# A change to a kernel

A Trainium2 kernel in raw Bass. Each change is traced through the code before it is run; then its result is given, and at the end why.

## The inputs

From the reference program:

~~~python
kernel_name = 'mk_decoder_preln_d1_seqx_r2_f2cef7'
~~~

The reference program's inputs, by name, type and shape:

~~~text
x: float32 [8, 224, 512]
ctx_1024: float32 [8, 750, 512]
mask_1x1xSxS2_fk0: float32 [1, 1, 224, 750]
L0_attn_qkv_w: float32 [1536, 512]
L0_attn_proj_w: float32 [512, 512]
L0_attn_proj_b: float32 [512]
L0_attn_curvature: float32 [1, 4, 1, 1]
L0_xattn_Wq: float32 [512, 512]
L0_xattn_bq: float32 [512]
L0_xattn_Wk: float32 [512, 512]
L0_xattn_bk: float32 [512]
L0_xattn_Wv: float32 [512, 512]
L0_xattn_bv: float32 [512]
L0_xattn_Wo: float32 [512, 512]
L0_xattn_bo: float32 [512]
L0_ffn_w_q: float32 [512, 2048]
L0_ffn_bn_gamma: float32 [2048]
L0_ffn_bn_beta: float32 [2048]
L0_ffn_keys: float32 [8, 128, 2, 128]
L0_ffn_down_embed: float32 [16384, 512]
L0_ffn_up_embed: float32 [16384, 512]
~~~

## The kernel

This version passes the check below. Parts that the changes do not touch are left out, as marked.

~~~python
from contextlib import ExitStack
import concourse.bass as bass
from concourse import mybir
F32 = mybir.dt.float32
U32 = mybir.dt.uint32
ALU = mybir.AluOpType
ACT = mybir.ActivationFunctionType
AX_X = mybir.AxisListType.X
B, S, D = 8, 224, 512
SC = 750
H, HD = 16, 32
N_SDPA, N_HYP, N_COS = 6, 4, 6
N_DOT = N_SDPA + N_COS
HEADS = (*range(N_SDPA), *range(N_SDPA + N_HYP, H), *range(N_SDPA, N_SDPA + N_HYP))
P = 128
KC = D // P
TT = 112
NT = S // TT
CT, NC = 125, SC // 125
# ... lines 20 to 22 left out
HYW = TT + S
LN_EPS = 1e-5
NEG = -3.0e38
SQRT_HD = float(HD) ** 0.5
def spread(ap, axis, n):
    ap = ap.unsqueeze(axis)
    shape = list(ap.shape)
    shape[axis] = n
    return ap.to_broadcast(shape)
class Steps:
    def __init__(self, sem, per):
        self.sem, self.per = sem, per
    def at(self, b, n):
        return b * self.per + n
def self_units():
    return ([(t, h) for t in range(NT) for h in range(N_DOT)]
            + [(t, h) for t in range(NT) for h in range(N_DOT, H)])
UNITS = self_units()
N_SDOT = NT * N_DOT
SELF_QUADS = [UNITS[u][:1] + (UNITS[u][1] // 4,) for u in range(0, NU, 4)]
NQ = NU // 4
TURNS = [0]
for turn_tile, _ in SELF_QUADS:
    TURNS.append(TURNS[-1] + turn_tile + 1)
QKV_ORDER = (0, 1, 3, 4, 2, 5)
N_NORM = N_COS + N_HYP
AHEAD_TILES = (B - 1) * S // P // 2 * 2
EDGE = (B - 1) * S - AHEAD_TILES * P
NRING, NLAST, NSELF = 6, 8, 12
ROOT_AT, LN_AT = 0, 4
RECIP_AT = {10: 0, 12: 1, 14: 2, 18: 4, 20: 3, 22: 5}
LAST_ROUND = N_SDOT // 4
FRONT_PE = {(0, 1): [("qkv_half", 0)], (0, 3): [("qkv_rest", 0), ("qkv", 1)], (1, 1): [("qkv", 2)], (2, 0): [("qkv", 3)],
            (3, 0): [("qkv", 4)], (3, 2): [("keys", 0)], (4, 0): [("qkv", 5)], (4, 2): [("keys", 1)], (5, 0): [("keys", 2)],
            (5, 1): [("turn_qk", 0)], (5, 2): [("turn_qk", 1)], (5, 3): [("turn_qk", 2)], (6, 0): [("keys", 3)],
            (6, 1): [("turn_qk", 3)], (6, 2): [("turn_qk", 4)], (6, 3): [("turn_qk", 5)], (7, 0): [("keys", 4)],
            (7, 3): [("keys", 5)]}
FRONT_DVE = {(1, 0): [("rotate", 0)], (1, 3): [("rotate", 1)], (1, 4): [("add_squares", 0), ("rotate", 2)],
             (2, 3): [("add_squares", 1), ("rotate", 3)], (2, 4): [("add_squares", 2)],
             (3, 3): [("add_squares", 3), ("close_sums", 0)], (4, 3): [("factors", 0)],
             (4, 4): [("scale_qk", 0), ("scale_qk", 1)], (5, 3): [("scale_qk", 2), ("scale_qk", 3)],
             (5, 4): [("keys_turned", 0)], (6, 4): [("keys_turned", 1)]}
FRONT_ACT = {(3, 0): ("values", 0), (3, 2): ("keys_out", 0), (4, 0): ("values", 1), (4, 2): ("keys_out", 1),
             (5, 0): ("keys_out", 2), (5, 1): ("turned", 0), (5, 3): ("turned", 2), (6, 0): ("keys_out", 3),
# ... lines 67 to 72 stand in the diff
            return ctx.enter_context(nc.sbuf_tensor(name, shape, dt))
        def sem(name):
            return ctx.enter_context(nc.semaphore(name))
        def steps(name, per):
            return Steps(sem(name), per)
        acc_flat = acc[:].rearrange("p n d -> p (n d)")
        xn_flat = xn_all[:].rearrange("p n d -> p (n d)")
        xt_flat = xn_t[:].rearrange("p c n -> p (c n)")
        w_qkv = acc_flat[:, 0:3 * KC * D].rearrange("p (c n) -> p c n", c=KC)
        x_in = acc_flat[0:TT, 3 * KC * D:3 * KC * D + NT * D].rearrange("p (t d) -> p t d", t=NT)
        w_proj, w_q, w_k = (xn_flat[:, i * KC * D:(i + 1) * KC * D].rearrange("p (c n) -> p c n", c=KC) for i in range(3))
        v_s = xn_flat[0:TT, 3 * KC * D:3 * KC * D + NT * D].rearrange("p (t d) -> p t d", t=NT)
        ctx_t = xt_flat[:, 0:KC * SC].rearrange("p (c n) -> p c n", c=KC)
        qk = xt_flat[0:TT, KC * SC:KC * SC + 2 * NT * (D + P)].rearrange("p (r n) -> p r n", r=2 * NT)
        rot_at = KC * SC + 2 * NT * (D + P)
        rot = xt_flat[0:TT, rot_at:rot_at + 3 * D].rearrange("p (i d) -> p i d", i=3)
        keys_t = w_in[:].rearrange("p (c n) -> p c n", c=KC + 1)
        w_v = sb("w_v", [P, KC, D])
        w_o = sb("w_o", [P, KC, D])
        proj_b = sb("proj_b", [P, D])
        bv = sb("bv", [P, D])
        bo = sb("bo", [P, D])
        bq = sb("bq", [P, KC])
        bk = sb("bk", [P, KC])
        rot_cos = sb("rot_cos", [TT, NT, HD])
        rot_sin = sb("rot_sin", [TT, NT, HD])
        curv = sb("curv", [P, N_HYP])
        mask = sb("mask", [TT, NT, SC])
        mask_bias = sb("mask_bias", [TT, NT, SC])
        ident = sb("ident", [P, P])
        causal = sb("causal", [TT, S])
        minus_half = sb("minus_half", [TT, NT])
        half = sb("half", [TT, 2 * NT * N_NORM])
        neg_curv = sb("neg_curv", [P, N_HYP])
        inv_curv = sb("inv_curv", [P, N_HYP])
        root_inv_curv = sb("root_inv_curv", [P, N_HYP])
        ones = sb("ones", [TT, 1])
        norm_add = sb("norm_add", [TT, N_NORM])
        factor = sb("factor", [TT, 2 * NT, H])
        k_t = sb("k_t", [P, KC, SC])
        v_c = sb("v_c", [CT, NC, D])
        x_b = sb("x_b", [TT, NT, D])
        x_n = sb("x_n", [TT, NT, D])
        act_t = sb("act_t", [P, KC, S])
# ... lines 117 to 127 left out
        x2_n = flat[:, 0:NT * D].rearrange("p (t d) -> p t d", t=NT)
# ... lines 129 to 132 left out
        squares = rot[:, 0:2, N_SDPA * HD:D]
# ... lines 134 to 141 left out
        x1 = sb("x1", [TT, NT, D])
# ... lines 143 to 204 left out
        v_done = steps("v_done", NC)
        v_ready = steps("v_ready", NC)
# ... lines 207 to 246 left out
        last = B - 1
# ... lines 248 to 270 left out
        def _(sp):
            def weight(dst, src, loaded):
                sp.dma_start(dst[:], src.rearrange("(c p) n -> p c n", p=P)).then_inc(loaded, 16)
            def next_inputs(b):
# ... lines 275 to 277 left out
                sp.wait_ge(v_done.sem, v_done.at(b, NC))
# ... lines 279 to 286 left out
            def experts_in():
# ... lines 288 to 300 left out
                for half in range(2):
                    first_w = a["ffn_wq"].rearrange("(c p) (f n) -> f p c n", p=P, n=P)[bass.ds(half * HF, 1)]
                    sp.dma_start(w_in[:, half * KC * P:(half + 1) * KC * P].rearrange("p (c n) -> p c n", c=KC),
                                 first_w.rearrange("o p c n -> (o p) c n")).then_inc(first_w_in, 16)
                for half in range(2):
                    first_k = a["keys_t"].rearrange("p (f n) -> f p n", n=NK)[bass.ds(half * HF, 1)]
# ... lines 307 to 316 left out
            for part in range(3):
                cols = slice(part * D, (part + 1) * D)
# ... lines 319 to 338 left out
        def _(pe):
# ... lines 340 to 346 left out
            def qkv(b, n, part=None):
# ... lines 348 to 359 left out
                for kc in {None: range(KC), 0: range(KC // 2), 1: range(KC // 2, KC)}[part]:
                    mm = nc.tensor.matmul(rows_bank(b, n)[0:TT, :], act_t[:, kc, t * TT:(t + 1) * TT],
                                          w_qkv[:, kc, third * D:(third + 1) * D],
# ... lines 363 to 389 left out
            def turn_qk(b, g):
# ... lines 391 to 401 left out
                for c in range(KC if r < 2 else 2):
                    src = qk[:, 2 * t + r, c * P:(c + 1) * P] if r < 2 else qk[:, 2 * t + c, D:D + P]
                    mm = nc.tensor.transpose(qk_bank(b, g)[:, c * TT:(c + 1) * TT], src, ident[0:TT, 0:TT])
                mm.then_inc(qk_tr.sem, 1)
            def front(b, q, place):
                if b is None:
                    return
                for stage, part in FRONT_PE.get((q, place), ()):
# ... lines 410 to 419 left out
            def hyp_scores(b, t):
# ... lines 421 to 423 left out
                for c in (KC - 1, KC):
                    for hh in range(N_HYP):
                        rows = head_rows_of(hh)
                        mm = nc.tensor.matmul(bank[hh][0:TT, 0:nk], q_s[rows, c, t * TT:(t + 1) * TT],
                                              keys_t[rows, c, 0:nk], start=(c == KC - 1), stop=(c == KC))
# ... lines 429 to 441 left out
            def values_group(b, j, prev, parts=range(KC)):
                if parts[0] == 0:
                    if j == 0:
                        pe.wait_ge(k_ready.sem, k_ready.at(b, 7))
                    elif j == 1 and prev is not None:
                        pe.wait_ge(x2_ready.sem, x2_ready.at(prev, NT))
                    else:
                        pe.wait_ge(v_ready.sem, v_ready.at(b, j))
                for kc in parts:
                    mm = nc.tensor.matmul(ps_y[0:CT, :], ctx_t[:, kc, j * CT:(j + 1) * CT], w_v[:, kc, :],
                                          start=(kc == 0), stop=(kc == KC - 1))
                if parts[-1] == KC - 1:
                    mm.then_inc(v_done.sem, 1)
# ... lines 455 to 463 left out
            def self_scores(b, s):
# ... lines 465 to 470 left out
                for i in range(4):
                    rows = head_rows_of(i)
                    mm = nc.tensor.matmul(bank[i][0:TT, 0:nk], q_s[rows, c, t * TT:(t + 1) * TT],
                                          keys_t[rows, c, 0:nk], start=True, stop=True)
# ... lines 475 to 492 left out
                else:
                    pe.wait_ge(k_ready.sem, k_ready.at(b, 2 * KC))
                for j in range(t + 1):
                    for i in range(4):
                        h = 4 * c + i
                        mm = nc.tensor.matmul(out_rows(i), v_s[:, j, h * HD:(h + 1) * HD],
                                              prob_s[:, s % 2, j, i, :], start=(j == 0), stop=(j == t))
                mm.then_inc(pv_done.sem, 1)
            def cross_scores(b, q, part):
                t, c = q % NT, q // NT
                if part == 1 or q >= 1:
                    pe.wait_ge(cs_masked.sem, cs_masked.at(b, 4 * q + 2 * part))
                for i in range(4):
                    rows = head_rows_of(i)
                    mm = nc.tensor.matmul(bank[i][0:TT, 0:HC], q_t[rows, c, t * TT:(t + 1) * TT],
                                          k_t[rows, c, part * HC:(part + 1) * HC], start=True, stop=True)
                mm.then_inc(cs_done.sem, 1)
            def cross_turn(b, u):
                pe.wait_ge(cp_ready.sem, cp_ready.at(b, u + 1))
                for i in range(2):
                    n = 2 * u + i
                    out = turn_bank[turn_place(n)]
                    if turn_place(n) == 2 and n % 8 == 2:
                        pe.wait_ge(co_ready.sem, co_ready.at(b, u // 4))
                    elif u >= 1:
                        pe.wait_ge(cpt_ready.sem, cpt_ready.at(b, turn_before(n) + 1))
                    for j in range(3):
                        o = (3 * i + j) * CT
                        mm = nc.tensor.transpose(out[0:CT, j * TT:(j + 1) * TT], cross_rows(b, u, 1)[:, 0, o:o + CT],
                                                 ident[0:TT, 0:TT])
                    mm.then_inc(cp_tr.sem, 1)
            def cross_weigh(b, q):
                if q >= 1:
                    pe.wait_ge(co_ready.sem, co_ready.at(b, q))
                else:
                    pe.wait_ge(so_ready.sem, so_ready.at(b, NQ))
                for j in range(NC):
                    if j % 3 == 0:
                        pe.wait_ge(cpt_ready.sem, cpt_ready.at(b, 8 * q + 6 + j // 3 + 1))
                    for i in range(4):
                        h = q // NT * 4 + i
                        mm = nc.tensor.matmul(out_rows(i), v_c[:, j, h * HD:(h + 1) * HD],
                                              prob_t[0:CT, i, j * TT:(j + 1) * TT], start=(j == 0),
                                              stop=(j == NC - 1))
# ... lines 537 to 544 stand in the diff
                    values_group(b, s - 2, prev)
                elif s == NC + 1:
                    keys_group(b, 7)
            def middle(b, prev):
                pe.wait_ge(q_turned.sem, q_turned.at(b, 2 * NT))
                pe.wait_ge(k_turned.sem, k_turned.at(b, NT))
                if prev is not None:
                    pe.wait_ge(k_ready.sem, k_ready.at(b, 6))
                    pe.wait_ge(cs_masked.sem, cs_masked.at(prev, NU))
                hyp_scores(b, 0)
                if prev is not None:
                    cross_weigh(prev, NQ - 2)
                else:
                    keys_group(b, START_KEYS + 1)
                hyp_scores(b, 1)
                if prev is not None:
                    for u in (NU - 4, NU - 3):
                        cross_turn(prev, u)
                else:
                    keys_group(b, START_KEYS + 2)
                self_scores(b, 0)
                keys_group(b, 6 if prev is not None else 7)
                if prev is not None:
                    for u in (NU - 2, NU - 1):
                        cross_turn(prev, u)
                    cross_weigh(prev, NQ - 1)
                self_scores(b, 1)
                values_group(b, 0, prev)
                if prev is not None:
                    spread_sums(prev, 1)
                for s in range(1, NQ + 2):
                    if 2 <= s < N_SDOT // 4:
                        self_scores(b, s)
                    fill(b, s, prev)
                    if 1 <= s <= NQ:
                        if s == 1 and prev is not None:
                            pe.wait_ge(act_ready.sem, act_ready.at(prev, 3 * NT))
                        self_turn(b, s - 1)
                    if s == NQ + 1:
                        spread_sums(b, 0)
                    if s >= 2:
                        self_weigh(b, s - 2, prev)
                for t in range(NT):
                    if t == 1:
# ... lines 589 to 592 left out
                values_group(b, NC - 1, prev, range(KC - 1))
# ... lines 594 to 599 left out
                values_group(b, NC - 1, prev, range(KC - 1, KC))
# ... lines 601 to 606 left out
            def turn_edge():
                pe.wait_ge(xn_edge_in, 16)
                pe.wait_ge(v_ready.sem, v_ready.at(last, NC))
# ... lines 610 to 695 left out
            def first_front():
                for n, j in enumerate(QKV_ORDER):
# ... lines 698 to 726 left out
        def _(dve):
# ... lines 728 to 773 left out
            def factors(b):
                dve.wait_ge(norms_ready.sem, norms_ready.at(b, 1))
                nc.vector.tensor_scalar(sums[:, :, 0:N_COS], norms[:, :, 0:N_COS], 1e-12, None, ALU.max)
                times = qk[:, :, D:].rearrange("p r (h d) -> p r h d", d=HD)
# ... lines 778 to 785 left out
            def scale_qk(b, r):
                view = qk[:, r, 0:D].rearrange("p (h d) -> p h d", h=H)
# ... lines 788 to 794 left out
            def front(b, q, place):
                if b is None:
                    return
                for stage, part in FRONT_DVE.get((q, place), ()):
# ... lines 799 to 813 left out
            def values_out(b, j):
                dve.wait_ge(v_done.sem, v_done.at(b, j + 1))
                nc.vector.tensor_tensor(v_c[:, j, :], ps_y[0:CT, :], bv[0:CT, :], ALU.add)\
                    .then_inc(v_ready.sem, 1)
# ... lines 818 to 832 left out
                                            spread_out(b, k, t)[:, 0:KC * TT].rearrange("p (c n) -> p c n", c=KC),
                                            ALU.mult)\
                        .then_inc(act_ready.sem, 1)
            def residual_2(b, t):
                if t == 0:
                    dve.wait_ge(x1b_ready.sem, x1b_ready.at(b, 1))
                dve.wait_ge(proj_done.sem, proj_done.at(b, NT + t + 1))
                nc.vector.tensor_tensor(x2[:, t, :], cross_bank(b, t)[0:TT, :], x_b[:, t, :], ALU.add)\
                    .then_inc(x2_ready.sem, 1)
            def output_stats(b, tiles=range(NT)):
                for t in tiles:
                    nc.vector.bn_stats(stats[:, t, :], x2[:, t, :])
                nc.vector.drain()
                for t in tiles:
                    nc.vector.bn_aggr(mean_var[:, t, :], stats[:, t, :])
                nc.vector.drain()
                cols = slice(tiles[0], tiles[-1] + 1)
                nc.vector.tensor_scalar(var_eps[:, cols], mean_var[:, cols, 1], LN_EPS, None, ALU.add)\
                    .then_inc(x2_var_ready.sem, 1)
            def output_normed(b, tiles=range(NT)):
                dve.wait_ge(x2_rstd_ready.sem, x2_rstd_ready.at(b, 1 + tiles[0]))
                for t in tiles:
                    nc.vector.tensor_scalar(x2_n[:, t, :], x2[:, t, :], mean_var[:, t, 0:1], rstd[:, t:t + 1],
                                            ALU.subtract, ALU.mult).then_inc(x2n_ready.sem, 1)
            def hyp_arg(b, g):
                t, hh = g // N_HYP, g % N_HYP
                nk = (t + 1) * TT
                dve.wait_ge(hyp_done.sem, hyp_done.at(b, t + 1))
                nc.vector.tensor_scalar(hyp_part(arg, t, hh), by_tile(bank[hh][0:TT, 0:nk]),
                                        neg_curv[0:TT, hh:hh + 1], 1.0 + 1e-7, ALU.mult, ALU.max)\
                    .then_inc(arg_ready.sem, 1)
            def shift(b, u):
                t, h = UNITS[u]
                nk = (t + 1) * TT
                if u < N_SDOT:
                    dve.wait_ge(s_done.sem, s_done.at(b, u // 4 + 1))
                    src = by_tile(bank[u % 4][0:TT, 0:nk])
                else:
                    src = hyp_part(hyp, t, h - N_DOT)
                if u >= NSELF:
                    dve.wait_ge(p_tr.sem, p_tr.at(b, TURNS[(u - NSELF) // 4 + 1]))
                dve.sem_inc(passed_dve, 1)
                nc.vector.tensor_tensor_reduce(by_tile(rows_s[:, u % NSELF, 0:nk]), src,
                                               by_tile(causal_of(t)), -1.0, 3.4e38,
# ... lines 877 to 884 stand in the diff
                    values_out(b, s - 2)
                if s == 3 and prev is not None:
                    output_stats(prev)
                if s == NC and prev is not None:
                    output_normed(prev)
            def middle(b, prev):
                if prev is not None:
                    shifted(prev, NU - 4)
                for g in range(N_HYP):
                    hyp_arg(b, g)
                if prev is not None:
                    shifted(prev, NU - 3)
                for g in range(N_HYP, N_HYP * NT):
                    hyp_arg(b, g)
                if prev is not None:
                    for u in (NU - 2, NU - 1):
                        shifted(prev, u)
                for u in range(4):
                    shift(b, u)
                dve.wait_ge(arg1_ready.sem, arg1_ready.at(b, 1))
                nc.vector.scalar_tensor_tensor(hyp, arg, -1.0, hyp, ALU.add, ALU.mult)\
                    .then_inc(hyp_sq_ready.sem, 1)
                if prev is not None:
                    inverses(prev, 1)
                for u in range(4, 8):
                    shift(b, u)
                values_out(b, 0)
                if prev is not None:
                    outputs(prev, 1)
                for s in range(1, NQ + 1):
                    for u in range(max(4 * s, 8), 4 * s + 4) if s < LAST_ROUND else range(4 * s, NU) if s == LAST_ROUND else ():
                        if u in RECIP_AT:
                            i = RECIP_AT[u]
                            if i == 0:
                                dve.wait_ge(hyp_scaled.sem, hyp_scaled.at(b, 1))
                            part = hyp[:, i // 2, (i % 2) * 2 * TT:(i % 2 + 1) * 2 * TT]
                            nc.vector.reciprocal(part, part)
                            nc.vector.drain()
                        shift(b, u)
                    fill(b, s, prev)
                inverses(b, 0)
                outputs(b, 0)
            def tail(b):
# ... lines 928 to 940 left out
                values_out(b, NC - 1)
# ... lines 942 to 1237 left out
        def _(pool):
# ... lines 1239 to 1261 left out
            def front(b):
                root(b, 0, slice(0, NT))
                for r in range(2 * NT):
                    pool.wait_ge(rot_parts.sem, rot_parts.at(b, r + 1))
                    nc.gpsimd.tensor_tensor(qk[:, r, 0:D], rot_a[:, r % 2, :], rot_b, ALU.add)\
                        .then_inc(rot_ready.sem, 1)
                    pool.wait_ge(rot_ready.sem, rot_ready.at(b, r + 1))
                    heads = qk[:, r, N_SDPA * HD:D]
# ... lines 1270 to 1304 left out
HF = 8
KD = 128
NK = 128
TOP = 8
NF = 2 * HF
TOK = B * S
NTF = TOK // P
# ... lines 1312 to 1315 left out
RING = 6
HU = TOP // 2
SPT = TOP // HU
NV = NTF * SPT
ND = TOP // HU
# ... lines 1321 to 1323 left out
PIECE_AT = {n0: i for i, (n0, n1) in enumerate(PIECES)}
def build_experts(nc, a, out, x2_dram, x2n_dram, acc, xn_all, xn_t, w_in, keys, gamma, beta, stats, ps_q, ps_m, ps_out, ident):
    with ExitStack() as ctx:
# ... lines 1327 to 1330 left out
        rows = sb("rows", [P, RING, HU, 2 * D])
# ... lines 1332 to 1338 left out
        q_t = sb("q_t", [P, TOK])
        best = sb("best", [P, 2, NTF, TOP])
        best_at = sb("best_at", [P, 2, NTF, TOP], U32)
        best_at_f = sb("best_at_f", [P, 2, NTF, TOP])
        top = sb("top", [P, NTF, TOP])
        at = sb("at", [P, NTF, TOP], U32)
        at_xy = sb("at_xy", [P, 2, PICK], U32)
        at_f = sb("at_f", [P, 2, PICK])
        chosen = sb("chosen", [P, 2, PICK])
        eight = sb("eight", [P, TOP])
        soft = sb("soft", [P, NTF, TOP])
        soft_sum = sb("soft_sum", [P, NTF])
        idx_next = sb("idx_next", [P, PICK], U32)
        gate_next = sb("gate_next", [P, PICK])
        idx = sb("idx", [P, PICK], U32)
        gate = sb("gate", [P, PICK])
        hidden = sb("hidden", [P, 2, HU])
        active = sb("active", [P, 2, HU])
        weight = sb("weight", [P, 2, HU])
        diag = sb("diag", [P, TOP, P])
        x2_in = sem("x2_in")
        ident_made = sem("ident_made")
        iota_ready = sem("iota_ready")
        w_loaded = [sem(f"w_loaded{s}") for s in range(2)]
        q_done = sem("q_done")
        bn_var = sem("bn_var")
        bn_std = sem("bn_std")
        affine_ready = sem("affine_ready")
        q_ready = sem("q_ready")
        sims_made = sem("sims_made")
        searched = sem("searched")
        soft_in = sem("soft_in")
        soft_out = sem("soft_out")
        idx_ready = sem("idx_ready")
        idx_here = sem("idx_here")
        rows_in = [sem(f"rows_in{g}") for g in range(RING)]
        rows_used = sem("rows_used")
        hidden_ready = sem("hidden_ready")
        active_ready = sem("active_ready")
        weight_ready = sem("weight_ready")
        diag_ready = sem("diag_ready")
        acc_done = sem("acc_done")
        out_stored = sem("out_stored")
        passed_dve = sem("passed_dve")
# ... lines 1383 to 1390 stand in the diff
            return ps_q[c]
        def sims_out(head, half, g):
            if head == 0 and half == 0:
                return ps_q[g // 2][:, (g % 2) * TPB * NK:(g % 2 + 1) * TPB * NK]
            return ps_m[g % 2][:, 0:TPB * NK]
        def sims_needed(head, half, g):
            if head == 0 and half == 0:
                return min(g // 2 * 2 + 2, NG)
            return NG * nth(head, half) + g + 1
        FIRST_SEARCHES = [(half, g) for n0, n1 in PIECES for half in range(2) for g in range(n0 // TPB, n1 // TPB)]
        def first_searched(half, g):
            return FIRST_SEARCHES.index((half, g)) + 1
        def piece_of(n0, n1):
            n = n1 - n0
            pair = q_t[:, 0:n * TOP * TOP].rearrange("p (t x y) -> p t x y", x=TOP, y=TOP)
            match = q_t[:, 0:2 * n * TOP * TOP].rearrange("p (s t k j) -> p s t k j", s=2, k=TOP, j=TOP)
            return pair, match
        def group(g):
            return range(g * TPB, min(NTF, (g + 1) * TPB))
        assert NTF % TPB == 0
        PE_STEPS = {k: [] for k in range(40)}
        DVE_STEPS = {k: [] for k in range(40)}
        for half, (p0, m0) in enumerate(((0, 12), (12, 23))):
            for i in range(2 * QC):
                PE_STEPS[p0 + i].append(("project", half, i))
            for c in range(QC):
                DVE_STEPS[p0 + 2 * c + 3].append(("count", half, c))
            DVE_STEPS[p0 + 10].append(("affine", half, 0))
            for g in range(NG):
                PE_STEPS[m0 + g].append(("match", half, g))
                DVE_STEPS[m0 + g + 2].append(("search", half, g))
        for k, part in ((32, 0), (33, 1), (34, 2), (35, 3)):
            DVE_STEPS[k].append(("pairs", 0, part))
        for k, part in ((36, 0), (36, 1), (37, 2), (38, 3), (39, 4)):
            DVE_STEPS[k].append(("choice", 0, part))
# ... lines 1426 to 1432 stand in the diff
                    2: [("search", 1, 3), ("search", 1, 4)], 3: [("search", 1, 5), ("search", 1, 6)],
                    4: [("pairs", 0, 0), ("pairs", 0, 1)], 5: [("pairs", 0, 2), ("pairs", 0, 3)],
                    6: [("choice", 0, 0), ("choice", 0, 1)], 7: [("choice", 0, 2), ("choice", 0, 3), ("choice", 0, 4)]}
        REST_ACT = {5: [("soften", 0, 0)]}
# ... lines 1437 to 1455 stand in the diff
            for h in range(HF):
                for v in range(NV):
                    def step():
                        for head, k in steps_in(h, v):
                            steps(head, k)
                    unit(h, v // SPT, v % SPT, step)
            finish()
        block = ctx.enter_context(nc.Block())
        @block.sync
        def _(sp):
            w_v = a["ffn_wq"].rearrange("(c p) (f n) -> f p c n", p=P, n=KD)
            k_v = a["keys_t"].rearrange("p (f n) -> f p n", n=NK)
            def block_in(head, half):
                f = head + half * HF
                src = w_v[bass.ds(f, 1)].rearrange("o p c n -> (o p) c n")
                sp.dma_start(w_q[:, half], src).then_inc(w_loaded[half], 16)
                src = k_v[bass.ds(f, 1)].rearrange("o p n -> (o p) n")
                sp.dma_start(keys[:, half], src).then_inc(w_loaded[half], 16)
            for dst, src in ((xn_all, x2n_dram), (acc, x2_dram)):
                sp.dma_start(dst[:, AHEAD_TILES:NTF, :], src.rearrange("(n p) d -> p n d", p=P)[:, AHEAD_TILES:NTF, :])\
                    .then_inc(x2_in, 16)
            for h in range(HF - 1):
                for half in range(2):
                    sp.wait_ge(sims_made, NG * nth(h, half) + NG)
                    block_in(h + 1, half)
            for t in range(NTF):
                sp.wait_ge(acc_done, NTF * (HF - 1) + t + 1 + 2)
                sp.dma_start(out.rearrange("b s d -> (b s) d")[t * P:(t + 1) * P, :], acc[:, t, :])\
                    .then_inc(out_stored, 16)
            sp.wait_ge(out_stored, 16 * NTF)
        @block.gpsimd
        def _(pool):
            nc.gpsimd.memset(ident[:], 0.0).then_inc(ident_made, 1)
            pool.wait_ge(ident_made, 1)
            nc.gpsimd.affine_select(out=ident[:], in_=ident[:], compare_op=ALU.not_equal, fill=1.0, base=0,
                                    pattern=[[-1, P]], channel_multiplier=1).then_inc(ident_made, 1)
            nc.gpsimd.iota(eight[:], [[1, TOP]], channel_multiplier=0, allow_small_or_imprecise_dtypes=True)\
                .then_inc(iota_ready, 1)
            table = a["experts"]
            for h in range(HF):
                for v in range(NV):
                    if h == 0 and v % SPT == 0 and v // SPT in PIECE_AT:
                        pool.wait_ge(idx_ready, PIECE_AT[v // SPT] + 1)
                        pool.sem_inc(passed_pool, 1)
                    if h >= 1 and v == 0:
                        pool.wait_ge(idx_ready, h + len(PIECES))
                        pool.sem_inc(passed_pool, 1)
                    if h >= 1 and v % (NV // 2) == 0:
# ... lines 1504 to 1518 stand in the diff
                n, c, part = nth(head, half), i // 2, i % 2
                if i == 0 and head >= 1:
                    pe.wait_ge(w_loaded[half], 32 * head)
                if part == 0:
                    if n == 2:
                        pe.wait_ge(searched, first_searched(0, min(2 * c + 1, NG - 1)))
                    elif n >= 3:
                        pe.wait_ge(q_ready, QC * (n - 1) + c + 1)
                for kc in (2 * part, 2 * part + 1):
                    mm = nc.tensor.matmul(q_bank(head, half, c)[:, 0:QN], w_q[:, half, kc, :], xn_t[:, kc, c * QN:(c + 1) * QN],
                                          start=(kc == 0), stop=(kc == KC - 1))
                if part == 1:
                    mm.then_inc(q_done, 1)
            def match_keys(head, half, g):
                n = nth(head, half)
                last_c = min(QC, -(-P * TPB * (g + 1) // QN))
                pe.wait_ge(q_ready, QC * n + (QC if n == 0 else max(2, last_c) if n == 1 else last_c))
                if n == 1 and g >= 2:
                    pe.wait_ge(searched, first_searched(1, g - 2))
                elif n >= 2:
                    pe.wait_ge(searched, NG * n + g - 1)
                for i in group(g):
                    mm = nc.tensor.matmul(sims_out(head, half, g)[:, (i % TPB) * NK:(i % TPB + 1) * NK],
                                          q_t[:, i * P:(i + 1) * P], keys[:, half, :], start=True, stop=True)
                mm.then_inc(sims_made, 1)
            def steps(head, k):
                for stage, half, part in steps_of(PE_STEPS, REST_PE, head, k):
# ... lines 1546 to 1557 stand in the diff
            def first_head():
                for i in range(2, 2 * QC):
                    project(0, 1, i)
                for g in range(NG):
                    match_keys(0, 0, g)
                for g in range(REST[0] // TPB):
                    match_keys(0, 1, g)
            pe.sem_inc(rows_used, 2 * RING)
            pe.sem_inc(q_done, QC + 1)
            first_head()
            run_heads(steps, unit, lambda: None)
        @block.vector
        def _(dve):
            def count(head, half, c):
                dve.wait_ge(q_done, QC * nth(head, half) + c + 1)
                nc.vector.bn_stats(stats[:, c, :], q_bank(head, half, c)[:, 0:QN])
                if c == QC - 1:
                    nc.vector.drain()
                    nc.vector.bn_aggr(mean_var[:], stats[:].rearrange("p c n -> p (c n)"))
                    nc.vector.drain()
                    nc.vector.tensor_scalar(var_eps[:], mean_var[:, 1:2], BN_EPS, None, ALU.add).then_inc(bn_var, 1)
            def affine(head, half):
                f = head + half * HF
                dve.wait_ge(bn_std, nth(head, half) + 1)
                nc.vector.reciprocal(rstd[:], std[:])
                nc.vector.drain()
                nc.vector.tensor_tensor(scale[:], rstd[:], gamma[:, bass.ds(f, 1)], ALU.mult)
                nc.vector.drain()
                nc.vector.tensor_tensor(shift[:], mean_var[:, 0:1], scale[:], ALU.mult)
                nc.vector.drain()
                nc.vector.tensor_tensor(shift[:], beta[:, bass.ds(f, 1)], shift[:], ALU.subtract)\
                    .then_inc(affine_ready, 1)
            def search(head, half, g):
                dve.wait_ge(sims_made, sims_needed(head, half, g))
                dve.sem_inc(passed_dve, 1)
                def sims(i):
                    return sims_out(head, half, g)[:, (i % TPB) * NK:(i % TPB + 1) * NK]
                for i in group(g):
                    nc.vector.max(best[:, half, i, :], sims(i))
                nc.vector.drain()
                for i in group(g):
                    last = nc.vector.max_index(best_at[:, half, i, :], best[:, half, i, :], sims(i))
                last.then_inc(searched, 1)
            def pairs(head, part, n0=0, n1=NTF):
# ... lines 1602 to 1628 left out
                    for s in range(2):
                        nc.vector.tensor_tensor(match[:, s].rearrange("p t k j -> p (t k) j"),
                                                spread(at_f[:, s, picks], 2, TOP),
                                                spread(eight[:], 1, (n1 - n0) * TOP), ALU.is_equal)
                elif part == 2:
                    for s in range(2):
                        nc.vector.tensor_tensor(match[:, s], match[:, s], spread(best_at_f[:, s, n0:n1], 2, TOP),
                                                ALU.mult)
                elif part == 3:
                    for s in range(2):
                        nc.vector.tensor_reduce(chosen[:, s, picks], match[:, s].rearrange("p t k j -> p (t k) j"),
                                                AX_X, ALU.add)
                else:
                    picked, gates = (idx, gate) if head == 0 else (idx_next, gate_next)
                    nc.vector.scalar_tensor_tensor(picked[:, picks], chosen[:, 0, picks], float(NK),
                                                   chosen[:, 1, picks], ALU.mult, ALU.add).then_inc(idx_ready, 1)
                    dve.wait_ge(soft_out, PIECE_AT[n0] + 1 if head == 0 else head + len(PIECES))
                    nc.vector.tensor_reduce(soft_sum[:, n0:n1], soft[:, n0:n1], AX_X, ALU.add)
                    nc.vector.drain()
                    nc.vector.reciprocal(soft_sum[:, n0:n1], soft_sum[:, n0:n1])
                    nc.vector.drain()
                    nc.vector.tensor_tensor(gates[:, picks].rearrange("p (t k) -> p t k", k=TOP), soft[:, n0:n1],
                                            spread(soft_sum[:, n0:n1], 2, TOP), ALU.mult)
            def steps(head, k):
                n0, n1 = REST if head == 0 else (0, NTF)
                for stage, half, part in steps_of(DVE_STEPS, REST_DVE, head, k):
                    if stage == "count":
                        count(head, half, part)
                    elif stage == "affine":
                        affine(head, half)
                    elif stage == "search":
                        search(head, half, part)
                    elif stage == "pairs":
                        pairs(head, part, n0, n1)
                    else:
                        choice(head, part, n0, n1)
            def add_rows(h, t):
                if h < 0:
                    return
                dve.wait_ge(rows_used, 2 * (NV * h + SPT * (t + 1) + RING))
                nc.vector.tensor_tensor(acc[:, t, :], acc[:, t, :], ps_out[t % 2][:], ALU.add).then_inc(acc_done, 1)
            def unit(h, t, s, step):
                v = SPT * t + s
# ... lines 1672 to 1680 stand in the diff
                if v == 0 and h >= 1:
                    nc.vector.drain()
                    nc.vector.tensor_copy(gate[:], gate_next[:])
                    nc.vector.drain()
                if s == 0:
                    add_rows(*two_before(h, t))
                step()
                dve.wait_ge(active_ready, NV * h + v + 1)
                nc.vector.tensor_tensor(weight[:, b, :], active[:, b, :], gate[:, HU * v:HU * (v + 1)], ALU.mult)\
                    .then_inc(weight_ready, 1)
            def add_last():
                for t in (NTF - 2, NTF - 1):
                    add_rows(HF - 1, t)
            def first_head():
                count(0, 0, QC - 1)
                affine(0, 0)
                for c in range(QC):
                    count(0, 1, c)
                affine(0, 1)
                dve.wait_ge(iota_ready, 1)
                for n0, n1 in PIECES[:-1]:
                    for half in range(2):
                        for g in range(n0 // TPB, n1 // TPB):
                            search(0, half, g)
                    for part in range(4):
                        pairs(0, part, n0, n1)
                    for part in range(5):
                        choice(0, part, n0, n1)
                nc.vector.drain()
            dve.sem_inc(acc_done, 2)
            first_head()
            run_heads(steps, unit, add_last)
        @block.scalar
        def _(act):
            def root(head, half):
                act.wait_ge(bn_var, nth(head, half) + 1)
                nc.scalar.activation(std[:], var_eps[:], ACT.Sqrt).then_inc(bn_std, 1)
            def affine(head, half):
                n = nth(head, half)
                act.wait_ge(affine_ready, n + 1)
                for c in range(QC):
                    if n >= 1:
                        act.wait_ge(sims_made, NG * (n - 1) + min(NG, -(-QN * (c + 1) // (P * TPB))))
# ... lines 1724 to 1736 left out
            def unit(h, t, s, step):
                v = SPT * t + s
                b = v % 2
                act.wait_ge(hidden_ready, NV * h + v + 1)
                nc.scalar.activation(active[:, b, :], hidden[:, b, :], ACT.Gelu_apprx_tanh).then_inc(active_ready, 1)
                act.wait_ge(weight_ready, NV * h + v + 1)
                act.wait_ge(rows_used, 2 * (NV * h + v - ND + 1 + RING))
                for k in range(HU):
                    nc.scalar.activation(diag[:, HU * (v % ND) + k, :], ident[:], ACT.Copy, scale=weight[:, b, k:k + 1])\
# ... lines 1746 to 1755 left out
def build(nc, a, out):
    x2_dram = nc.dram_tensor("x2_dram", [TOK, D], F32, kind="Internal").ap()
    x2n_dram = nc.dram_tensor("x2n_dram", [TOK, D], F32, kind="Internal").ap()
    with ExitStack() as ctx:
        def sb(name, shape):
            return ctx.enter_context(nc.sbuf_tensor(name, shape, F32))
        acc = sb("acc", [P, NTF, D])
        xn_all = sb("xn_all", [P, NTF, D])
# ... lines 1764 to 1780 left out
def kernel(**inputs):
# ... lines 1782 to 1785 left out
    rows = np.concatenate([np.arange(h * HD, (h + 1) * HD) for h in HEADS])
    qkv = inputs["L0_attn_qkv_w"].reshape(3, D, D)[:, rows, :].reshape(3 * D, D)
# ... lines 1788 to 1791 left out
    arrays = {
# ... lines 1793 to 1796 left out
        "w_proj_t": inputs["L0_attn_proj_w"][:, rows].T,
# ... lines 1798 to 1813 left out
    out = nc.dram_tensor("out_0", (B, S, D), mb.dt.float32, kind="ExternalOutput").ap()
    build(nc, aps, out)
    return run(nc, [{"in_" + k: v for k, v in arrays.items()}], core_ids=[0]).results[0]["out_0"]
~~~

## The check

Each version is built for the chip and then run in the instruction-level simulator with its race detector on. The run must end, and the outputs must be finite and agree with the reference within bounds. A version can fail by a data race, a semaphore race, a deadlock, NaN or inf, wrong values, a read of memory that it has not written, or a refusal by the build. The simulator fills memory that was never written with NaN and refuses most reads of bytes that still belong to an earlier tile. The race detector takes semaphore waits and drains, with what follows from them, as order. Queue order serves between TensorE's matmuls and transposes, except in the row-tile case below; on another engine it does not order a compute instruction's write after an earlier compute instruction's read, whatever the distance. It also counts as data races, when nothing orders them, two engines on one PSUM bank and 32-partition quadrant, reads included; two matmuls from different row tiles of one tiling mode into one bank and quadrant; and two Pool instructions in which different Q7 cores both read or both write the same 16 partitions, the cores being counted from each operand's start partition. A wait on an engine's compute instruction covers its earlier compute instructions. Most reads of SBUF or PSUM bytes last written under another tensor's name are refused, padding included.

## Change 1, to the kernel above

~~~diff
--- before.py
+++ after.py
@@ -67,6 +67,7 @@
              (6, 1): ("turned", 3), (6, 3): ("turned", 5), (7, 0): ("keys_out", 4), (7, 3): ("keys_out", 5)}
 FRONT_FIRST = ((5, 0), (6, 0))
 START_KEYS = 4
+START_VALUES = {1: 1, 3: 2, 5: 3, 7: 4}
 def build_attention(nc, a, x2_dram, x2n_dram, acc, xn_all, xn_t, w_in, keys, gamma, beta, q_stats, ps_s, ps_t, ps_o, ps_y):
     with ExitStack() as ctx:
         def sb(name, shape, dt=F32):
@@ -537,8 +538,8 @@
                 mm.then_inc(cpv_done.sem, 1)
             def fill(b, s, prev):
                 if prev is None:
-                    if s < NC - 1:
-                        values_group(b, s, prev)
+                    if s in START_VALUES:
+                        values_group(b, START_VALUES[s], prev)
                 elif s in (1, 2):
                     cross_out(prev, s - 1)
                 elif 3 <= s < NC + 1:
@@ -877,8 +878,8 @@
                                                ALU.add, ALU.min, neg_max[:, u:u + 1]).then_inc(s_shifted.sem, 1)
             def fill(b, s, prev):
                 if prev is None:
-                    if s < NC - 1:
-                        values_out(b, s)
+                    if s in START_VALUES:
+                        values_out(b, START_VALUES[s])
                 elif s in (1, 2):
                     residual_2(prev, s - 1)
                 elif 3 <= s < NC + 1:
@@ -1383,8 +1384,8 @@
         passed_pool = sem("passed_pool")
         def nth(head, half):
             return 2 * head + half
-        def uses(slot):
-            return (NV - 1 - slot) // RING + 1
+        def turn(h, v):
+            return divmod(NV * h + v, RING)
         def q_bank(head, half, c):
             if head == 0 and half == 1:
                 return (ps_m[0], ps_m[1], ps_out[0], ps_out[1])[c]
@@ -1426,7 +1427,8 @@
         ACT_STEPS = {9: [("root", 0, 0)], 10: [("affine", 0, 0)], 21: [("root", 1, 0)], 22: [("affine", 1, 0)],
                      35: [("soften", 0, 0)]}
         N_STEPS = 40
-        LAST_AT = 20
+        LEAD = 20
+        AHEAD = 0
         REST = PIECES[-1]
         REST_PE = {0: [("match", 1, 3), ("match", 1, 4)], 3: [("match", 1, 5), ("match", 1, 6)]}
         REST_DVE = {0: [("search", 0, 3), ("search", 0, 4)], 1: [("search", 0, 5), ("search", 0, 6)],
@@ -1437,19 +1439,22 @@
         FIRST_REST = ((0,), (1,), (2,), (3,), (4, 5), (6, 7))
         def steps_of(table, rest, head, k):
             return (rest if head == 0 else table).get(k, ())
-        START_AT = 1
-        def unit_of(head, k):
-            if head == 1:
-                return START_AT + k // 2
-            return NV * (head - 1) - (NV - LAST_AT) + 1 + k * NV // N_STEPS
-        DEAL = {}
-        for v, found in enumerate(FIRST_REST):
-            DEAL[v] = [(0, k) for k in found]
-        for head in range(1, HF):
-            for k in range(N_STEPS):
-                DEAL.setdefault(unit_of(head, k), []).append((head, k))
+        FIRST_TURNS = [0, *(min(N_STEPS, 2 * max(0, v - 1) if v < 6 else 10 + (30 * (v - 5) + 16) // 17) for v in range(NV))]
+        SECOND_TURNS = [0, 1, 2, 3, 4, 5, 6, 7, 8, 10, 12, 13, 14, 15, 16, 17, 18, 20]
+        SECOND_AT = NV - len(SECOND_TURNS) + 1
         def steps_in(h, v):
-            return DEAL.get(NV * h + v, ())
+            if h == 0:
+                found = [(0, k) for k in (FIRST_REST[v] if v < len(FIRST_REST) else ())]
+                found += [(1, k) for k in range(FIRST_TURNS[v], FIRST_TURNS[v + 1])]
+                if v >= SECOND_AT:
+                    found += [(2, k) for k in range(SECOND_TURNS[v - SECOND_AT], SECOND_TURNS[v - SECOND_AT + 1])]
+                return found
+            found = []
+            if h + 1 < HF and v + LEAD < N_STEPS:
+                found.append((h + 1, v + LEAD))
+            if h + 2 < HF and v >= NV - LEAD:
+                found.append((h + 2, v - NV + LEAD))
+            return found
         def two_before(h, t):
             return (h, t - 2) if t >= 2 else (h - 1, NTF - 2 + t)
         def run_heads(steps, unit, finish):
@@ -1504,15 +1509,15 @@
                         part = slice(v // (NV // 2) * PICK // 2, (v // (NV // 2) + 1) * PICK // 2)
                         nc.gpsimd.tensor_copy(idx[:, part], idx_next[:, part]).then_inc(idx_here, 1)
                         pool.wait_ge(idx_here, 2 * (h - 1) + v // (NV // 2) + 1)
-                    last = v - RING if v >= RING else v + (NV - 1 - v) // RING * RING - NV
+                    slot = turn(h, v)[1]
                     for k in range(HU):
                         if k % 2 == 0:
-                            pool.wait_ge(rows_used, 2 * (NV * h + last + RING) + k // 2 + 1)
+                            pool.wait_ge(rows_used, 2 * (NV * h + v) + k // 2 + 1)
                             pool.sem_inc(passed_pool, 1)
                         e = v * HU + k
-                        pool.indirect_dma_start(rows[:, v % RING, k, :], None, table[:, :],
+                        pool.indirect_dma_start(rows[:, slot, k, :], None, table[:, :],
                                                 bass.IndirectOffsetOnAxis(ap=idx[:, e:e + 1], axis=0))\
-                            .then_inc(rows_in[v % RING], 16)
+                            .then_inc(rows_in[slot], 16)
         @block.tensor
         def _(pe):
             def project(head, half, i):
@@ -1546,12 +1551,13 @@
                     (project if stage == "project" else match_keys)(head, half, part)
             def unit(h, t, s, step):
                 v = SPT * t + s
+                slot = turn(h, v)[1]
                 step()
                 if s == 0:
                     pe.wait_ge(acc_done, NTF * h + t + 1)
                 for k in range(HU):
                     pe.wait_ge(diag_ready, HU * (NV * h + v) + k + 1)
-                    mm = nc.tensor.matmul(ps_out[t % 2][:], diag[:, HU * (v % ND) + k, :], rows[:, v % RING, k, D:],
+                    mm = nc.tensor.matmul(ps_out[t % 2][:], diag[:, HU * (v % ND) + k, :], rows[:, slot, k, D:],
                                           start=(s == 0 and k == 0), stop=(s == SPT - 1 and k == HU - 1))
                     if k % 2 == 1:
                         mm.then_inc(rows_used, 1)
@@ -1672,9 +1678,10 @@
                 b = v % 2
                 if h == 0 and v == SPT * AHEAD_TILES:
                     dve.wait_ge(x2_in, 32)
-                dve.wait_ge(rows_in[v % RING], 16 * HU * (uses(v % RING) * h + v // RING + 1))
+                turns, slot = turn(h, v)
+                dve.wait_ge(rows_in[slot], 16 * HU * (turns + 1))
                 for k in range(HU):
-                    down = rows[:, v % RING, k, 0:D]
+                    down = rows[:, slot, k, 0:D]
                     last = nc.vector.tensor_tensor_reduce(down, down, xn_all[:, t, :], 1.0, 0.0, ALU.mult, ALU.add,
                                                           hidden[:, b, k:k + 1])
                 last.then_inc(hidden_ready, 1)
~~~

### Trace

1. The diff, hunk by hunk.
   - `START_VALUES = {1: 1, 3: 2, 5: 3, 7: 4}` is a new constant.
   - PE `fill`, first batch: values groups 1..4 move from s=1..4 to s=1,3,5,7 (`ps_y`, `v_done`, `v_ready`).
   - DVE `fill`: the matching `values_out` moves the same way (`v_c`).
   - `uses(slot)` becomes `turn(h, v) = divmod(NV*h+v, RING)`.
   - `LAST_AT` becomes `LEAD = 20`; `AHEAD = 0` has no printed use.
   - `DEAL` is replaced by `FIRST_TURNS`, `SECOND_TURNS`, `SECOND_AT` and a new `steps_in`, shared by PE, DVE and ACT.
   - Pool, PE and DVE index `rows` and `rows_in` by the continuous slot. Pool's wait on `rows_used` and DVE's on `rows_in` are rewritten.

2. Constants. NT=2, NC=6, 32 units, NQ=8. TOK=1792, NTF=14, HU=4, SPT=2, NV=28, ND=2, RING=6. NG and TPB are not printed. The entries match 1,3..6 and `REST[0] // TPB` fit NG=7, TPB=2. The four-entry `q_bank` gives QC=4.

3. Values groups. Does the set stay whole? j=0 stands before the loop, j=1..4 at s=1,3,5,7, and j=5 after it. PE loops s to 9 and DVE to 8, so s=7 is reached on both. `values_group` waits `v_ready.at(b, j)`, which guards `ps_y` against overwrite. `values_out` waits `v_done.at(b, j + 1)`.
   Could DVE and PE cross? DVE reaches fill(s) after shift up to 4s+3, which needs `p_tr` for turns 0..s-3. PE reaches fill(s) after `self_scores(s)`, which for s=2..5 waits for the shifts through unit 4s-1 (round s-1), and after turn s-2 and weigh s-3, whose units were shifted by round s-2. At s=7 DVE has shifted all 32 units, and PE needs only turn 5 before it. No cycle arises in the printed lines. Group 5 waits for `v_ready` 5, met by the `values_out` at s=7. This closes.

4. Ring, Pool side. Let n = 28h+v. PE presets `rows_used` to 12 and adds 2 per unit. The slot's former owner is unit n-6, whose first half brings 12+2(n-6)+1 = 2n+1 and second half 2n+2. The wait `2 * (NV * h + v) + k // 2 + 1` asks 2n+1 at k=0 and 2n+2 at k=2. For n=0: 1 and 2, met by the preset. For n=28 (slot 4): 57 and 58, from unit 22, which is also slot 4. For n=223: 447 and 448, from unit 217. Exact.
   DVE also reads and writes `rows[:, slot, k, 0:D]`. PE's count follows `diag_ready`, `weight_ready`, `active_ready` and `hidden_ready`, so DVE's use is covered.

5. Ring, DVE side. Each use adds 4×16=64 to `rows_in[slot]`, and unit n is use n//6+1 of its slot. The wait is 64*(turns+1): n=0 gives 64, n=28 gives 320, n=223 gives 2432. The Trainium skill (DMA: Bandwidth & Descriptors) warns that DMAs in flight sharing a semaphore can fill a count early. Here the four are waited for in full, and each pair of the next four in that slot cannot start until PE has used its rows, after DVE passed. PE's matmul takes the same slot. This closes.

6. `FIRST_TURNS` by hand. With f(v) = 2*max(0,v-1) for v<6, unit v gets head 1 steps f(v-1)..f(v)-1. f(1)=0, f(2)=2, f(3)=4, f(4)=6, f(5)=8. f(6) = 10+46//17 = 12. Then 14, 16, 18, 19, 21 (v=11), 23 (v=12), 25, 26, 28, 30, 32 (v=17), 33, 35, 37, 39, 40 (v=22). All 40 steps are dealt once.
   Unit 6 holds steps 8, 9, 10, 11, and unit 12 holds 21 and 22. The old rule `START_AT + k // 2` put 9 in unit 5 and 10 in unit 6, 21 in unit 11 and 22 in unit 12.

7. Can unit 6 carry both 9 and 10? DVE step 9 is `count(1, 0, 3)`, which increments `bn_var`. ACT step 9 is `root(1, 0)`, which increments `bn_std`. DVE step 10 is `affine(1, 0)`, whose first instruction is `dve.wait_ge(bn_std, nth(head, half) + 1)`, value 3.
   In DVE `unit`, `step()` stands before the `tensor_tensor` that increments `weight_ready`. So with v=6 DVE waits for `bn_std` 3 before giving `weight_ready` its seventh increment.
   In ACT `unit`, the lines from `def` through the diag activation are printed without a gap and contain no `step()`. They contain `act.wait_ge(weight_ready, NV * h + v + 1)`, value 7. ACT's `step()` call is in the left-out lines, but it can only come after that wait.

8. Could `bn_std` reach 3 otherwise? Its printed increment is `root`'s. Halves (0,0) and (0,1) make 1 and 2, matching the exact n+1 wait. Head 1's root is dealt to ACT only in unit 6 by the shared `steps_in`. The cycle is DVE affine(1,0) → ACT root(1,0) → ACT's wait on `weight_ready` 7 → DVE's weight of unit 6, which is queued behind affine. Queue order makes it independent of timing. Is unit 6 reachable? Units 0..5 hold head 1 steps only to 7 and the head 0 rest; there `soften` (step 5, unit 4) precedes choice part 4 (step 7, unit 5), one unit apart. So unit 6 is reached, and unit 12 would repeat the cycle with steps 21 and 22.

9. Head 2 in h=0. `SECOND_TURNS` has 18 entries, so `SECOND_AT` = 11. Units 11..19 take steps 0..9 and unit 20 takes 10 and 11. Head 1's step 37 (choice part 2) and 38 (part 3) are in unit 21. Those use `match`, a view of `q_t`. `affine_ready` for head 2 is given in unit 20, before they run. ACT's affine body is left out, but PE reads `q_t` behind `q_ready`, so ACT likely overwrites `q_t` under those parts, a likely second fault. It lies beyond unit 6.

10. Heads from h=1 on. Units 0..19 take (h+1, 20..39) and units 8..27 take (h+2, 0..19), one step of each head per unit. Root and affine are one unit apart. At v=18 step 38 of the nearer head precedes step 10 of the farther one, so `match` has been read before `affine_ready`. That stretch closes on DVE order.

11. Weighing. The values move and the ring arithmetic hold. The `root` and `affine` pair sharing unit 6 forms a wait cycle between DVE and ACT, certain on every schedule and met before the `q_t` overlap of unit 20. The forecast is that the run stops in head 0, unit 6, with DVE waiting on `bn_std` and ACT on `weight_ready`.

Verdict before the run: it deadlocks (chance of passing: 4 in 100).

### Result

The version deadlocked.

~~~text
DeadlockException: Deadlock detected!
simulate(): machine quiescent with 22 timeline(s) still parked — deadlock:
  Core 0: ACT waits for DVE, DVE waits for ACT.
  Core 0: ACT is stuck at I-24965 (EventSemaphore, just before kernel.py:1752): e_weight_ready (Sem215) is 6 and must be >= 7. DVE I-21781 (TensorTensor, kernel.py:1696) would add 1, but comes 7 instructions after I-21773, where DVE is stuck; 217 more instructions would add to it.
  Core 0: DVE is stuck at I-21773 (Reciprocal, kernel.py:1588): e_bn_std (Sem197) is 2 and must be >= 3. ACT I-24971 (Activation, kernel.py:1724) would add 1, but comes 6 instructions after I-24965, where ACT is stuck; 13 more instructions would add to it.
  Core 0: SP is stuck at I-15100 (DMACopy, kernel.py:1476): e_sims_made (Sem200) is 14 and must be >= 21. PE I-18951 (Matmult, kernel.py:1546) would add 1, but comes 6 instructions after I-18941, where PE is stuck; 97 more instructions would add to it.
  Core 0: PE is stuck at I-18941 (Matmult, kernel.py:1560): e_diag_ready (Sem21
~~~

## Trying a fix

Trace steps 7 and 8 found it: DVE holds at `bn_std` 2 of 3 while ACT holds at `weight_ready` 6 of 7. `FIRST_TURNS` groups steps 9 and 10, and likewise 21 and 22, in one unit. Each pair needs a unit boundary. SP's `sims_made` 14 follows; PE's message is cut.

~~~diff
--- before.py
+++ after.py
@@ -1440,5 +1440,5 @@
         def steps_of(table, rest, head, k):
             return (rest if head == 0 else table).get(k, ())
-        FIRST_TURNS = [0, *(min(N_STEPS, 2 * max(0, v - 1) if v < 6 else 10 + (30 * (v - 5) + 16) // 17) for v in range(NV))]
+        FIRST_TURNS = [min(N_STEPS, 2 * max(0, v - 1)) for v in range(NV + 1)]
         SECOND_TURNS = [0, 1, 2, 3, 4, 5, 6, 7, 8, 10, 12, 13, 14, 15, 16, 17, 18, 20]
         SECOND_AT = NV - len(SECOND_TURNS) + 1
~~~

Steps 9, 10, 21 and 22 land in units 5, 6, 11 and 12. PE's head 2 step 0 in unit 11 needs `q_ready` 13 from ACT's unit 12, whose `rows_used` wait of 34 is met by unit 10. Step 38 now shares unit 20 with head 2's step 10 and precedes it, which closes the likely `q_t` overlap. Left-out ACT lines and overlapping heads remain the risk, which looks moderate. Chance of passing: 85 in 100.

The patched version passed the check.

The run confirms that the cycle between DVE and ACT is gone, and it was in the simulator, not on a chip. The patch cures it by dealing head 1 as the old `START_AT + k // 2` did, so it gives up the spread of steps 10 to 39 over units 6 to 22. The early start of head 2, the ring and the values groups stay. That the `q_t` overlap existed rests on left-out ACT lines; no run tested it alone.

## Why change 1 failed

The deciding rule comes from the order of calls in the code: DVE runs its steps before the weight, ACT after waiting for it, so `root` must be dealt at least one unit before its `affine`. The old `unit_of` kept head 1's apart because each pair of steps that shared a unit began at an even number.

A chip would hang as well: the waits are in the instruction streams, and the Trainium skill's page on debugging hangs names unsatisfiable semaphore waits as a cause.

The trace in hindsight. The forecast was right, and steps 6 to 8 decided it.

Step 3 is false at s=6: "after shift up to 4s+3, which needs `p_tr` for turns 0..s-3". At s=6 DVE shifts units 24 to 31 and needs turns 0..4. PE has issued turn 4 at s=5, so the step's conclusion stands.

Step 7 placed ACT's `step()` in left-out lines; the message confirms that `root` comes after the wait. Step 9 rests on ACT's left-out `affine` body, and the failing version stopped before that stretch. The patched version lacks the overlap: head 1's step 38 and head 2's step 10 share unit 20, where DVE runs step 38 first.

To carry over. When a change redeals pipeline steps over units shared by several engines, list the steps of each unit and check every producer and consumer pair against where each engine runs its steps relative to that unit's own handshake. Here `root` on ACT and `affine` on DVE must not share a unit.
